# A change to a kernel

A Trainium2 kernel in raw Bass. Each change is traced through the code before it is run; then its result is given, and at the end why.

## The inputs

From the reference program:

~~~python
kernel_name = 'mk_vit_tower_cls_d1_tok_img1024_r4_d35e48'
~~~

The reference program's inputs, by name, type and shape:

~~~text
x: float32 [4, 512, 256, 4]
cls_tok: float32 [1, 1, 256]
L0_tok_W0: float32 [512, 256]
L0_tok_W1: float32 [512, 256]
L0_tok_Wo: float32 [256, 512]
L0_attn_Wq1: float32 [256, 256]
L0_attn_Wq2: float32 [256, 256]
L0_attn_Wk1: float32 [256, 256]
L0_attn_Wk2: float32 [256, 256]
L0_attn_Wv: float32 [256, 512]
L0_attn_Wc: float32 [512, 256]
L0_attn_lq1: float32 [16, 16]
L0_attn_lk1: float32 [16, 16]
L0_attn_lq2: float32 [16, 16]
L0_attn_lk2: float32 [16, 16]
L0_ffn_router_w: float32 [64, 256]
L0_ffn_correction_bias: float32 [64]
L0_ffn_up_w: float32 [64, 256, 128]
L0_ffn_down_w: float32 [64, 128, 256]
L0_ffn_shared_up_w: float32 [256, 512]
L0_ffn_shared_down_w: float32 [512, 256]
~~~

## The kernel

This version passes the check below. Parts that the changes do not touch are left out, as marked.

~~~python
from contextlib import ExitStack
import math
import concourse.bass as bass
from concourse import mybir
ALU = mybir.AluOpType
ACT = mybir.ActivationFunctionType
F32 = mybir.dt.float32
BF16 = mybir.dt.bfloat16
F32R = mybir.dt.float32r
AX_X = mybir.AxisListType.X
LN_EPS = 1e-05
LAMBDA_INIT = 0.8 - 0.6 * math.exp(-0.3 * (2 - 1))
ROUTE_SCALE = 2.5
MASKED = -1.0e30
def wait(eng, sem, value):
    if not (isinstance(value, int) and value <= 0):
        eng.wait_ge(sem, value)
def vit_layer(nc, x, cls_tok, W0, W1, Wo, Wq1, Wq2, Wk1, Wk2, Wv, Wc, lq1, lk1, lq2, lk2,
              router_w, correction_bias, up_w, down_w, shared_up_w, shared_down_w, out):
    B, S, D, E = x.shape
# ... lines 21 to 25 left out
    H = lq1.shape[0]
    HS = lq1.shape[1]
    VD = 2 * HS
    HG = P // (2 * HS)
    NG = H // HG
    XT = S // P
    NQ = S // P
    NR = NQ + 1
    rn = [P] * NQ + [T - S]
    N = B * T
    NT = -(-N // P)
    tn = [min(P, N - P * t) for t in range(NT)]
    NX = up_w.shape[0]
    I = up_w.shape[2]
# ... lines 40 to 51 left out
    with ExitStack() as ctx:
# ... lines 53 to 61 left out
        sel = sb("sel", [P, 2, 2, HG, P], F32R)
        which = sb("which", [P, HG, 2])
        blk = sb("blk", [P, NG, TC])
        qblk = sb("qblk", [P, 2, NG * TC + P - TC], F32R)
# ... lines 66 to 69 left out
        neg_half = sb("neg_half", [P, HG * NQ])
# ... lines 71 to 80 left out
        wq = sb("wq", [P, DC, NG * P])
        wk = sb("wk", [P, DC, NG * P])
# ... lines 83 to 92 left out
        xh = sb("xh", [P, 2, D])
        xt = sb("xt", [P, DC, T])
        qs = sb("qs", [P, 2, NG, T + 1], F32R)
        ks = sb("ks", [P, 2, NG, T + 1], F32R)
# ... lines 97 to 106 left out
        yraw = sb("yraw", [P, HG * NQ, VD])
        ytail = sb("ytail", [1, H, VD])
        y = sb("y", [P, HG * NQ, VD])
        ysum = sb("ysum", [P, 2, HG * NQ])
        ysq = sb("ysq", [P, HG * NQ, VD])
        yrs = sb("yrs", [P, HG * NQ])
        yn = sb("yn", [P, NR, H * VD])
        yt = sb("yt", [P, 2, H * VD // P, P])
# ... lines 115 to 118 left out
        lt = sb("lt", [TC, 1])
        lt2 = sb("lt2", [H, 1])
        rt = sb("rt", [H, 2])
        ct = sb("ct", [H, 1])
        att_tail = sb("att_tail", [P, NR * H])
        tm = sb("tm", [H, H * VD])
        names = """consts_in wtok_in wattn_in x_in pool_const dve_const setup lam_exp wt_ps wt_even wt_odd
            x_ps x_sb gu_ps gate_sb hid_sb to_ps h_sb st_sb mv_sb veps_sb rs_sb xh_sb xht_ps xht_sb
            qk_ps hi_sb lo_sb qkt_ps qkt_hi qkt_lo qblk_sb v_ps v_sb rp_ps rpq_sb rpk_sb
            ts_ps tmax_sb texp_sb tcopy_sb tstep tatt_sb tt_ps tt_sb tv_ps tm_sb ty_ps ty_sb
            s_ps max_sb exp_sb coef_sb att_sb att_ps attt_even attt_odd pv_ps y_sb
            nstep yc_sb ysq_sb yvar_sb yrs_sb yrs_scaled yn_sb yt_ps yt_sb pc_ps pc_sb h_out o_out""".split()
        sems = {n: sem(n) for n in names}
        (consts_in, wtok_in, wattn_in, x_in, pool_const, dve_const, setup, lam_exp, wt_ps, wt_even, wt_odd,
         x_ps, x_sb, gu_ps, gate_sb, hid_sb, to_ps, h_sb, st_sb, mv_sb, veps_sb, rs_sb, xh_sb, xht_ps, xht_sb,
         qk_ps, hi_sb, lo_sb, qkt_ps, qkt_hi, qkt_lo, qblk_sb, v_ps, v_sb, rp_ps, rpq_sb, rpk_sb,
         ts_ps, tmax_sb, texp_sb, tcopy_sb, tstep, tatt_sb, tt_ps, tt_sb, tv_ps, tm_sb, ty_ps, ty_sb,
         s_ps, max_sb, exp_sb, coef_sb, att_sb, att_ps, attt_even, attt_odd, pv_ps, y_sb,
         nstep, yc_sb, ysq_sb, yvar_sb, yrs_sb, yrs_scaled, yn_sb, yt_ps, yt_sb, pc_ps, pc_sb, h_out, o_out
         ) = (sems[n] for n in names)
        TP = 4
        YB = 6
        BG = 7
        SLOTS = H * NQ
        GU = 2 * EC
# ... lines 144 to 150 stand in the diff
        w1_raw = flat[:, EC * D:2 * EC * D].rearrange("p (c d) -> p c d", c=EC)
        wo_raw = flat[:, 2 * EC * D:2 * EC * D + DC * DE].rearrange("p (c d) -> p c d", c=DC)
        wt_jobs = []
        for raw, dst in ((w0_raw, w0t), (w1_raw, w1t)):
            for d in range(DC):
                for e in range(EC):
                    wt_jobs.append((raw[:, e, d * P:(d + 1) * P], dst[:, d, e * P:(e + 1) * P]))
        for e in range(EC):
            for d in range(DC):
                wt_jobs.append((wo_raw[:, d, e * P:(e + 1) * P], wot[:, e, d * P:(d + 1) * P]))
        def token_pieces():
            return ([("x", c) for c in range(DC)] + [("gu", k) for k in range(GU)] + [("to", i) for i in range(NR)]
                    + [("xh", i) for i in range(NR)] + [("qkt", 0)])
        projection_pieces = [("yt", 0)]
        for i in range(NR):
            projection_pieces += ([("yt", i + 1)] if i + 1 < NR else []) + [("pc", i)]
        def schedule(first, last):
            at = [[] for _ in range(2 * (last_slot + 1))]
# ... lines 169 to 198 stand in the diff
            return at
        prologue = ([(k, i, 0) for k, i in token_pieces()] + [("qk", j, 0) for j in range(2 * NG)]
                    + [("rp", 0, 0), ("rp", 1, 0)])
        plan = schedule(False, False)
        slot_of = {piece: k // 2 for k, at_k in enumerate(plan) for piece in at_k}
        last_piece = [piece for at_k in plan for piece in at_k][-1]
        centre_slot = [slot_of[("ty", 0, 0)] + 1] + [NQ * HG * k + L_PV for k in range(1, NG)]
        norm_rows = [slot_of[("xh", i, 1)] - 1 for i in range(NR)]
        def bank_of(k):
            return {(0, 1): 1, (1, 1): 3}.get((k // 2 % NQ, k % 2), BG) if k < 2 * SLOTS else BG
        def score_view(i):
            nk, k = P * (i + 1), 2 * (i % 2)
            if 2 * nk <= 512:
                return ps[:, k, :].rearrange("p (m n) -> p m n", m=2)[:, :, 0:nk]
            return ps[:, k:k + 2, 0:nk]
        def left(kind, i, t):
            return {"x": (x_sb, t * DC + (i + 1)), "gu": (hid_sb, t * GU + (i + 1)), "to": (h_sb, t * NR + (i + 1)),
                    "xh": (xht_sb, t * NR + (i + 1)), "qk": (lo_sb, t * (2 * NG) + (i + 1)), "qkt": (qkt_lo, t + 1),
                    "v": (v_sb, t * NR + (i + 1)), "tt": (tt_sb, t + 1), "tv": (tm_sb, t + 1), "ty": (ty_sb, t + 1),
                    "rp": ((rpq_sb, rpk_sb)[i % 2], t * H + (i // 2 + 1)),
                    "yt": (yt_sb, t * NR + (i + 1)), "pc": (pc_sb, t * NR + (i + 1))}[kind]
        block = ctx.enter_context(nc.Block())
        def load_x(sp, b):
# ... lines 222 to 231 stand in the diff
            for w, dst in (((Wq1, Wq2), wq), ((Wk1, Wk2), wk)):
                for m in range(2):
                    for c in range(DC):
                        sp.dma_start(dst[:, c, :].rearrange("p (j m k) -> p j m k", m=2, k=HS)[:, :, m, :],
                                     w[m][c * P:(c + 1) * P, :].rearrange("p (j k) -> p j k", k=HS)
                                     ).then_inc(wattn_in, 16)
            sp.dma_start(wv[:, :, :], Wv.rearrange("(c p) d -> p c d", p=P)).then_inc(wattn_in, 16)
            sp.dma_start(wc[:, :, :], Wc.rearrange("(c p) d -> p c d", p=P)).then_inc(wattn_in, 16)
            def store(b, ready, src, dst, done):
                for i in range(NR):
                    sp.wait_ge(ready, b * NR + (i + 1))
                    sp.dma_start(dst[bass.ds(b * T + P * i, rn[i]), :], src[0:rn[i], i, :]).then_inc(done, 16)
            sp.wait_ge(x_ps, DC)
            load_x(sp, 1)
            store(0, h_sb, h, h_dram, h_out)
            sp.wait_ge(x_ps, 2 * DC)
            load_x(sp, 2)
            store(1, h_sb, h, h_dram, h_out)
            with sp.Fori(1, B - 2) as b:
                sp.wait_ge(x_ps, b * DC + 2 * DC)
                load_x(sp, b + 2)
                store(b - 1, pc_sb, o, o_dram, o_out)
                store(b + 1, h_sb, h, h_dram, h_out)
            store(B - 3, pc_sb, o, o_dram, o_out)
            store(B - 1, h_sb, h, h_dram, h_out)
            store(B - 2, pc_sb, o, o_dram, o_out)
            store(B - 1, pc_sb, o, o_dram, o_out)
            sp.wait_ge(h_out, 16 * NR * B)
            sp.wait_ge(o_out, 16 * NR * B)
        @block.gpsimd
        def _(pool):
            nc.gpsimd.memset(ident[:, :], 0.0).then_inc(pool_const, 1)
            nc.gpsimd.memset(causal[:, :], 0.0).then_inc(pool_const, 1)
            nc.gpsimd.memset(first_row[:, :], 0.0).then_inc(pool_const, 1)
            nc.gpsimd.memset(own_head[:, :], 1.0).then_inc(pool_const, 1)
            nc.gpsimd.memset(neg_half[:, :], -0.5).then_inc(pool_const, 1)
            nc.gpsimd.memset(eps[:, :], LN_EPS).then_inc(pool_const, 1)
            nc.gpsimd.memset(ones[:, :], 1.0).then_inc(pool_const, 1)
            pool.wait_ge(pool_const, 7)
            nc.gpsimd.affine_select(out=ident[:, :], in_=ident[:, :], compare_op=ALU.not_equal, fill=1.0,
                                    base=0, pattern=[[-1, P]], channel_multiplier=1).then_inc(pool_const, 1)
            nc.gpsimd.affine_select(out=causal[:, :], in_=causal[:, :], compare_op=ALU.is_ge, fill=MASKED,
                                    base=0, pattern=[[-1, P]], channel_multiplier=1).then_inc(pool_const, 1)
            nc.gpsimd.affine_select(out=own_head[:, :], in_=own_head[:, :], compare_op=ALU.is_ge, fill=0.0,
                                    base=0, pattern=[[1, H * VD]], channel_multiplier=-VD).then_inc(pool_const, 1)
            pool.wait_ge(pool_const, 10)
            nc.gpsimd.affine_select(out=own_head[:, :], in_=own_head[:, :], compare_op=ALU.is_ge, fill=0.0,
                                    base=VD - 1, pattern=[[-1, H * VD]], channel_multiplier=VD
                                    ).then_inc(pool_const, 1)
            nc.gpsimd.tensor_copy(identb[:, :], ident[:, :]).then_inc(pool_const, 1)
            nc.gpsimd.memset(first_row[0:1, 0:1], 1.0).then_inc(pool_const, 1)
            def norm_scale(t):
                wait(pool, mv_sb, t * NR + NR)
                nc.gpsimd.tensor_tensor(rs[:, :], mv[:, :, 1], eps[:, :], ALU.add).then_inc(veps_sb, 1)
                pool.wait_ge(veps_sb, t + 1)
                nc.gpsimd.tensor_tensor(rs[:, :], rs[:, :], neg_half[:, 0:NR], ALU.pow).then_inc(rs_sb, 1)
            def head_scale(b, k):
                m = 1 if k == 0 else P
                pool.wait_ge(yc_sb, b * NN + (k + 1))
                nc.gpsimd.tensor_tensor(ysq[0:m, :, :], y[0:m, :, :], y[0:m, :, :], ALU.mult).then_inc(ysq_sb, 1)
                pool.wait_ge(yvar_sb, b * NN + (k + 1))
                nc.gpsimd.tensor_tensor(yrs[0:m, :], ysum[0:m, 1, :], neg_half[0:m, :], ALU.pow).then_inc(yrs_sb, 1)
            def batch(b, first, last):
                if not first:
                    head_scale(b - 1, NG)
                todo = [(centre_slot[k], k) for k in range(NG)]
                if not last:
                    todo.append((slot_of[("to", NR - 1, 1)], None))
                for _, k in sorted(todo, key=lambda e: e[0]):
                    if k is None:
                        norm_scale(b + 1)
                    else:
                        head_scale(b, k)
            norm_scale(0)
            batch(0, True, False)
            with pool.Fori(1, B - 1) as b:
                batch(b, False, False)
            batch(B - 1, False, True)
            head_scale(B - 1, NG)
        @block.scalar
        def _(act):
            act.wait_ge(dve_const, 6)
            nc.scalar.activation(lam_s[:, :, :], lam_s[:, :, :], ACT.Exp).then_inc(lam_exp, 1)
            for n, (_, dst) in enumerate(wt_jobs):
                if n % 2 == 0:
                    act.wait_ge(wt_ps, n + 1)
                    nc.scalar.copy(dst, ps[:, n % 8, 0:P]).then_inc(wt_even, 1)
            def piece(kind, i, t, bank):
                src = ps[:, bank, :]
                if kind == "x":
                    act.wait_ge(x_ps, t * DC + (i + 1))
                    wait(act, gu_ps, t * GU)
                    nc.scalar.copy(xt_tok[:, i, :], src).then_inc(x_sb, 1)
                elif kind == "gu":
                    act.wait_ge(gu_ps, t * GU + (i + 1))
                    wait(act, hid_sb, t * GU + max(i - 1, 0))
                    nc.scalar.activation(gate[:, i % 2, :], src[:, 0:S // 2], ACT.Relu).then_inc(gate_sb, 1)
                elif kind == "xh":
                    act.wait_ge(xht_ps, t * NR + (i + 1))
                    wait(act, v_ps, t * NR)
                    nc.scalar.copy(xt[:, :, P * i:P * i + rn[i]],
                                   src[:, 0:DC * rn[i]].rearrange("p (c n) -> p c n", c=DC)).then_inc(xht_sb, 1)
                elif kind == "qk":
                    g = i // 2
                    act.wait_ge(qk_ps, t * (2 * NG) + (i + 1))
                    wait(act, rp_ps, t * (2 * H) - 2 * H + 2 * HG * (g + 1))
# ... lines 338 to 340 left out
                elif kind == "qkt":
                    act.wait_ge(qkt_ps, t + 1)
                    wait(act, ts_ps, t)
                    nc.scalar.activation(qs[:, 0, :, S:T].rearrange("p g n -> p (g n)"), src[:, 0:NG], ACT.Copy,
                                         scale=HS ** -0.5)
                    nc.scalar.activation(ks[:, 0, :, S:T].rearrange("p g n -> p (g n)"), src[:, NG:2 * NG], ACT.Copy
                                         ).then_inc(qkt_hi, 1)
                elif kind == "v":
                    m = rn[i]
                    act.wait_ge(v_ps, t * NR + (i + 1))
                    wait(act, pv_ps, t * SLOTS)
                    wait(act, tv_ps, t)
                    nc.scalar.copy(v[0:m, i, :], src[0:m, :]).then_inc(v_sb, 1)
                elif kind == "rp" and i % 2 == 0:
                    n = i // 2
                    act.wait_ge(rp_ps, t * (2 * H) + (i + 1))
                    wait(act, s_ps, t * SLOTS + NQ * (n - 1))
# ... lines 358 to 361 left out
                elif kind == "yt":
                    act.wait_ge(yt_ps, t * NR + (i + 1))
                    nc.scalar.copy(yt[:, i % 2, :, 0:rn[i]],
                                   src[:, 0:H * VD // P * rn[i]].rearrange("p (c n) -> p c n", n=rn[i])
                                   ).then_inc(yt_sb, 1)
                elif kind == "pc":
                    act.wait_ge(pc_ps, t * NR + (i + 1))
                    nc.scalar.copy(o[0:rn[i], i, :], src[0:rn[i], 0:D]).then_inc(pc_sb, 1)
            def tail_exp(b):
                act.wait_ge(tmax_sb, b + 1)
                wait(act, tatt_sb, b)
                nc.scalar.activation(pt[:, :], ps[0:TC, 0:2, :].rearrange("p k n -> p (k n)")[:, 0:T], ACT.Exp,
                                     bias=negt[:, 0:1], accum_out=lt[:, 0:1]).then_inc(texp_sb, 1)
                act.wait_ge(texp_sb, b + 1)
                wait(act, tt_ps, b)
                nc.scalar.copy(pt2[:, :], pt[2 * HS:3 * HS, :])
                nc.scalar.copy(lt2[:, :], lt[2 * HS:3 * HS, :]).then_inc(tcopy_sb, 1)
            def batch(b, first, last):
                at = schedule(first, last)
                for s in range(last_slot + 1):
                    c = s - L_TURN - 1
                    if c >= 0 and c < SLOTS and c % 2 == 1:
                        i = c % NQ
                        act.wait_ge(att_ps, b * SLOTS + (c + 1))
                        wait(act, pv_ps, b * SLOTS + max(c - NQ + 1, 0))
                        nc.scalar.copy(att_t[:, po[i]:po[i + 1]], ps[:, TP + 1, 0:P * (i + 1)]).then_inc(attt_odd, 1)
                    for kind, i, dt in at[2 * s]:
                        piece(kind, i, b + dt, bank_of(2 * s))
                    if s == SLOTS // 2 and not first:
                        act.wait_ge(o_out, b * (NR * 16))
                    if s < SLOTS:
                        n, i = divmod(s, NQ)
                        nk = P * (i + 1)
                        act.wait_ge(max_sb, b * SLOTS + (s + 1))
                        wait(act, att_ps, b * SLOTS + (s - 2 * NQ + 1 if n >= 2 else 0))
                        for m in range(2):
                            e = nc.scalar.activation(pr[:, n % 2, m, po[i]:po[i] + nk], score_view(i)[:, m, :],
# ... lines 399 to 405 stand in the diff
            for k, (kind, i, t) in enumerate(prologue):
                piece(kind, i, t, k % 4)
            tail_exp(0)
            batch(0, True, False)
# ... lines 410 to 417 stand in the diff
            nc.vector.memset(hid_tok[:, :, 0:1], 0.0).then_inc(dve_const, 1)
            nc.vector.memset(sel[:, :, :, :, :].bitcast(F32), 0.0).then_inc(setup, 1)
            nc.vector.memset(blk[:, :, :], 0.0).then_inc(setup, 1)
            nc.vector.memset(q4[:, :, :, :].bitcast(F32), 0.0).then_inc(dve_const, 1)
            nc.vector.memset(qblk[:, :, :].bitcast(F32), 0.0).then_inc(setup, 1)
            nc.vector.memset(qs[:, :, :, T:T + 1].bitcast(F32), 0.0).then_inc(dve_const, 1)
            nc.vector.memset(ks[:, :, :, T:T + 1].bitcast(F32), 0.0).then_inc(dve_const, 1)
            dve.wait_ge(consts_in, 5 * 16)
            nc.vector.tensor_tensor(lam_in[:, 0:2, :, :], lam_in[:, 0:4:2, :, :], lam_in[:, 1:4:2, :, :], ALU.mult
                                    ).then_inc(setup, 1)
            dve.wait_ge(setup, 4)
            nc.vector.tensor_reduce(lam_s[:, :, :], lam_in[:, 0:2, :, :], AX_X, ALU.add).then_inc(dve_const, 1)
            dve.wait_ge(pool_const, 13)
            nc.vector.tensor_reduce(which[:, :, :], ident[:, :].rearrange("p (j m d) -> p j m d", m=2, d=HS), AX_X,
                                    ALU.add).then_inc(setup, 1)
            for qk, places in enumerate((((0, 1), (2, 3)), ((0, 2), (1, 3)))):
                for part in range(2):
                    for j in range(HG):
                        for c in places[part]:
                            cp = nc.vector.tensor_copy(
                                sel[:, qk, part, j, :].rearrange("p (m c d) -> p m c d", m=2, d=HS)[:, :, c, :],
                                ident[:, 2 * HS * j:2 * HS * (j + 1)].rearrange("p (m d) -> p m d", m=2))
            cp.then_inc(setup, 1)
            dve.wait_ge(setup, 6)
            for g in range(NG):
                for m in range(2):
                    cp = nc.vector.tensor_copy(blk[:, g, 2 * HS * m + HG * g:2 * HS * m + HG * (g + 1)],
# ... lines 445 to 454 left out
            for n, (_, dst) in enumerate(wt_jobs):
# ... lines 456 to 459 left out
            def piece(kind, i, t, bank):
                src = ps[:, bank, :]
                if kind == "gu":
                    c, half = divmod(i, 2)
                    dve.wait_ge(gate_sb, t * GU + (i + 1))
                    wait(dve, to_ps, t * NR)
                    nc.vector.tensor_tensor(hid_tok[:, c, 1 + S // 2 * half:1 + S // 2 * (half + 1)], gate[:, i % 2, :],
                                            src[:, S // 2:S], ALU.mult).then_inc(hid_sb, 1)
                elif kind == "to":
                    m = rn[i]
                    dve.wait_ge(to_ps, t * NR + (i + 1))
                    wait(dve, h_out, t * (NR * 16))
# ... lines 472 to 479 left out
                elif kind == "qk":
                    g = i // 2
                    dst = (qs, ks)[i % 2]
                    dve.wait_ge(hi_sb, t * (2 * NG) + (i + 1))
# ... lines 484 to 486 left out
                elif kind == "qkt":
                    dve.wait_ge(qkt_hi, t + 1)
                    for dst, a, sc in ((qs, 0, HS ** -0.5), (ks, NG, 1.0)):
                        lo = nc.vector.scalar_tensor_tensor(
                            out=dst[:, 1, :, S:T].rearrange("p g n -> p (g n)"), in0=src[:, a:a + NG], scalar=sc,
# ... lines 492 to 495 left out
                    for part in range(2):
                        for g in range(NG):
# ... lines 498 to 500 left out
                elif kind == "rp" and i % 2 == 1:
                    n = i // 2
                    dve.wait_ge(rp_ps, t * (2 * H) + (i + 1))
                    wait(dve, s_ps, t * SLOTS + NQ * (n - 1))
                    nc.vector.tensor_copy(k4[:, n % 2, :], src).then_inc(rpk_sb, 1)
                elif kind == "tt":
# ... lines 507 to 509 left out
                elif kind == "tv":
                    dve.wait_ge(tv_ps, t + 1)
                    nc.vector.tensor_tensor(tm[:, :], own_head[:, :], src[0:H, :], ALU.mult).then_inc(tm_sb, 1)
                elif kind == "ty":
# ... lines 514 to 516 left out
            def normalise(t, i):
                m = rn[i]
                dve.wait_ge(rs_sb, t + 1)
                wait(dve, xht_ps, t * NR + max(i - 1, 0))
                nc.vector.tensor_scalar(xh[0:m, i % 2, :], h[0:m, i, :], mv[0:m, i, 0:1], rs[0:m, i:i + 1],
# ... lines 522 to 524 left out
                nc.vector.tensor_reduce(negt[:, :], ps[0:TC, 0:2, :].rearrange("p k n -> p (k n)")[:, 0:T], AX_X,
                                        ALU.max, negate=True).then_inc(tmax_sb, 1)
            def tail_combine(b):
                dve.wait_ge(tcopy_sb, b + 1)
                nc.vector.reciprocal(rt[:, 0:1], lt[0:H, :]).then_inc(tstep, 1)
                nc.vector.reciprocal(rt[:, 1:2], lt2[:, :]).then_inc(tstep, 1)
                dve.wait_ge(tstep, b * 4 + 2)
                nc.vector.tensor_tensor(ct[:, :], rt[:, 1:2], neg_lam_col[:, :], ALU.mult).then_inc(tstep, 1)
                dve.wait_ge(tstep, b * 4 + 3)
                nc.vector.tensor_scalar(pt2[:, :], pt2[:, :], ct[:, 0:1], None, ALU.mult).then_inc(tstep, 1)
                dve.wait_ge(tstep, b * 4 + 4)
                nc.vector.scalar_tensor_tensor(out=pt2[:, :], in0=pt[0:H, :], scalar=rt[:, 0:1], in1=pt2[:, :],
                                               op0=ALU.mult, op1=ALU.add).then_inc(tatt_sb, 1)
            def coefs(b, n):
                dve.wait_ge(exp_sb, b * SLOTS + NQ * (n + 1))
                nc.vector.reciprocal(rc[:, n % 2, :, :], lsum[:, n % 2, :, :]).then_inc(coef_sb, 1)
                dve.wait_ge(coef_sb, b * (2 * H) + (2 * n + 1))
                nc.vector.scalar_tensor_tensor(out=coef[:, n % 2, :], in0=lsum[:, n % 2, 0, :],
                                               scalar=neg_lam[:, n:n + 1], in1=rc[:, n % 2, 1, :], op0=ALU.mult,
                                               op1=ALU.mult).then_inc(coef_sb, 1)
                dve.wait_ge(coef_sb, b * (2 * H) + (2 * n + 2))
            def take_y(b, n):
                dve.wait_ge(pv_ps, b * SLOTS + NQ * (n + 1))
                nc.vector.tensor_tensor(yraw[:, NQ * (n % HG):NQ * (n % HG + 1), :],
                                        ps[:, YB, 0:NQ * VD].rearrange("p (i d) -> p i d", d=VD),
                                        rc[:, n % 2, 0, :].unsqueeze(2).to_broadcast([P, NQ, VD]), ALU.mult
                                        ).then_inc(y_sb, 1)
            def centre(b, k):
                m = 1 if k == 0 else P
                c = b * (3 * NN) + 3 * k
                if k:
                    dve.wait_ge(y_sb, b * H + HG * k)
                else:
                    dve.wait_ge(ty_sb, b + 1)
                src = yraw if k else ytail
                nc.vector.tensor_reduce(ysum[0:m, 0, :], src[0:m, :, :], AX_X, ALU.add).then_inc(nstep, 1)
                dve.wait_ge(nstep, c + 1)
                nc.vector.tensor_scalar(ysum[0:m, 0, :], ysum[0:m, 0, :], 1.0 / VD, None, ALU.mult).then_inc(nstep, 1)
                dve.wait_ge(nstep, c + 2)
                nc.vector.tensor_tensor(y[0:m, :, :], src[0:m, :, :],
                                        ysum[0:m, 0, :].unsqueeze(2).to_broadcast([m, HG * NQ, VD]), ALU.subtract
                                        ).then_inc(yc_sb, 1)
            def spread(b, k):
                m = 1 if k == 0 else P
                c = b * (3 * NN) + 3 * k
                dve.wait_ge(ysq_sb, b * NN + (k + 1))
                nc.vector.tensor_reduce(ysum[0:m, 1, :], ysq[0:m, :, :], AX_X, ALU.add).then_inc(nstep, 1)
                dve.wait_ge(nstep, c + 3)
                nc.vector.tensor_scalar(ysum[0:m, 1, :], ysum[0:m, 1, :], 1.0 / VD, LN_EPS, ALU.mult, ALU.add
                                        ).then_inc(yvar_sb, 1)
            def scale_y(b, k):
                m = 1 if k == 0 else P
                dve.wait_ge(yrs_sb, b * NN + (k + 1))
                nc.vector.tensor_scalar(yrs[0:m, :], yrs[0:m, :], 1.0 - LAMBDA_INIT, None, ALU.mult
                                        ).then_inc(yrs_scaled, 1)
                dve.wait_ge(yrs_scaled, b * NN + (k + 1))
                if k == 0:
                    wait(dve, yt_ps, b * NR)
                    nc.vector.tensor_tensor(yn[0:1, NQ, :].rearrange("p (h d) -> p h d", d=VD), y[0:1, :, :],
                                            yrs[0:1, :].unsqueeze(2).to_broadcast([1, HG * NQ, VD]), ALU.mult
                                            ).then_inc(yn_sb, 1)
                    return
                for j in range(HG):
                    hd = HG * (k - 1) + j
                    last = nc.vector.tensor_tensor(
                        yn[:, 0:NQ, VD * hd:VD * (hd + 1)], y[:, NQ * j:NQ * (j + 1), :],
                        yrs[:, NQ * j:NQ * (j + 1)].unsqueeze(2).to_broadcast([P, NQ, VD]), ALU.mult)
                last.then_inc(yn_sb, 1)
            def batch(b, first, last):
                at = schedule(first, last)
                for s in range(last_slot + 1):
                    c = s - L_TURN - 1
                    if c >= 0 and c < SLOTS and c % 2 == 0:
                        i = c % NQ
                        dve.wait_ge(att_ps, b * SLOTS + (c + 1))
                        wait(dve, pv_ps, b * SLOTS + max(c - NQ + 1, 0))
                        nc.vector.tensor_copy(att_t[:, po[i]:po[i + 1]], ps[:, TP, 0:P * (i + 1)]
                                              ).then_inc(attt_even, 1)
                    if s < SLOTS:
                        n, i = divmod(s, NQ)
                        dve.wait_ge(s_ps, b * SLOTS + (s + 1))
                        nc.vector.tensor_reduce(negm[:, n % 2, i, :], score_view(i), AX_X, ALU.max, negate=True
                                                ).then_inc(max_sb, 1)
                    for kind, i, dt in at[2 * s]:
                        piece(kind, i, b + dt, bank_of(2 * s))
                    c = s - L_ATT
                    if c >= 0 and c < SLOTS:
                        n, i = divmod(c, NQ)
                        if i == 0:
                            coefs(b, n)
                        cut = slice(po[i], po[i + 1])
                        nc.vector.scalar_tensor_tensor(out=pr[:, n % 2, 0, cut], in0=pr[:, n % 2, 1, cut],
# ... lines 617 to 625 stand in the diff
                    if s >= L_PV + NQ - 1 and (s - L_PV) % NQ == NQ - 1:
                        take_y(b, (s - L_PV) // NQ)
                    if not last:
                        for i in range(NR):
                            if norm_rows[i] == s:
                                normalise(b + 1, i)
                    if not first:
                        if s == 0:
                            centre(b - 1, NG)
                        if s == 1:
                            spread(b - 1, NG)
                        if s == NORM_Y - 1:
                            scale_y(b - 1, NG)
                    for k in range(NG):
                        if s == centre_slot[k]:
                            centre(b, k)
                        if s == centre_slot[k] + 1:
                            spread(b, k)
                        if s == centre_slot[k] + 3:
                            scale_y(b, k)
            for k, (kind, i, t) in enumerate(prologue):
                if kind == "xh":
                    normalise(t, i)
                piece(kind, i, t, k % 4)
            tail_max(0)
            tail_combine(0)
            batch(0, True, False)
            with dve.Fori(1, B - 1) as b:
                batch(b, False, False)
            batch(B - 1, False, True)
            centre(B - 1, NG)
            spread(B - 1, NG)
            scale_y(B - 1, NG)
        @block.tensor
        def _(pe):
# ... lines 661 to 663 left out
            for n, (raw, _) in enumerate(wt_jobs):
# ... lines 665 to 673 left out
            def piece(kind, i, t, bank):
# ... lines 675 to 681 left out
                elif kind == "gu":
                    c, half = divmod(i, 2)
                    cols = slice(S // 2 * half, S // 2 * (half + 1))
                    pe.wait_ge(x_sb, t * DC + DC)
                    for k, w in enumerate((w0t, w1t)):
# ... lines 687 to 690 left out
                elif kind == "to":
# ... lines 692 to 700 left out
                elif kind == "xh":
# ... lines 702 to 705 left out
                    for c in range(DC):
                        last = nc.tensor.transpose(dst[:, c * m:(c + 1) * m], xh[0:m, i % 2, c * P:(c + 1) * P],
                                                   ident[0:m, 0:m])
                    last.then_inc(xht_ps, 1)
                elif kind == "qk":
# ... lines 711 to 717 left out
                elif kind == "qkt":
                    pe.wait_ge(xht_sb, t * NR + NR)
                    for j in range(2 * NG):
                        w, g = ((wq, wk)[j // NG], j % NG)
# ... lines 722 to 731 left out
                elif kind == "rp":
                    n, qk = divmod(i, 2)
                    g, j = divmod(n, HG)
                    src = (qs, ks)[qk]
                    pe.wait_ge(lo_sb, t * (2 * NG) + (2 * g + qk + 1))
                    for part in range(2):
                        last = nc.tensor.matmul(dst, sel[:, qk, part, j, :], src[:, part, g, 0:S],
                                                start=(part == 0), stop=(part == 1))
                    last.then_inc(rp_ps, 1)
                elif kind == "tt":
# ... lines 742 to 747 left out
                elif kind == "tv":
# ... lines 749 to 754 left out
                elif kind == "ty":
# ... lines 756 to 758 left out
                elif kind == "yt":
                    m = rn[i]
                    pe.wait_ge(yn_sb, t * NN + NN)
# ... lines 762 to 766 left out
                    last.then_inc(yt_ps, 1)
                elif kind == "pc":
                    m = rn[i]
                    pe.wait_ge(yt_sb, t * NR + (i + 1))
                    for c in range(H * VD // P):
                        last = nc.tensor.matmul(dst[0:m, 0:D], yt[:, i % 2, c, 0:m], wc[:, c, :],
                                                start=(c == 0), stop=(c == H * VD // P - 1))
                    last.then_inc(pc_ps, 1)
            def tail_scores(b):
                wait(pe, exp_sb, b * SLOTS)
                pe.wait_ge(qblk_sb, b + 1)
                pe.wait_ge(lo_sb, b * (2 * NG) + 2 * NG)
                for a, z, bank in ((0, S, 0), (S, T + 1, 1)):
                    for g in range(NG):
                        for k in range(4):
                            last = nc.tensor.matmul(ps[:, bank, 0:z - a], qblk[:, k // 2, TC * g:TC * g + P],
                                                    ks[:, k % 2, g, a:z], start=(g == 0 and k == 0),
                                                    stop=(g == NG - 1 and k == 3))
# ... lines 785 to 792 left out
            def scores(b, s):
                n, i = divmod(s, NQ)
                nk = P * (i + 1)
                if s >= 2:
                    pe.wait_ge(exp_sb, b * SLOTS + (s - 1))
# ... lines 798 to 808 left out
                last.then_inc(s_ps, 1)
            def turn(b, c):
                n, i = divmod(c, NQ)
                pe.wait_ge(att_sb, b * SLOTS + (c + 1))
                wait(pe, attt_even if c % 2 == 0 else attt_odd, b * (SLOTS // 2) + c // 2)
                for j in range(i + 1):
                    last = nc.tensor.transpose(ps[:, TP + c % 2, P * j:P * (j + 1)],
                                               pr[:, n % 2, 0, po[i] + P * j:po[i] + P * (j + 1)], ident[:, :])
                last.then_inc(att_ps, 1)
            def values(b, c):
                n, i = divmod(c, NQ)
                pe.wait_ge(attt_even if c % 2 == 0 else attt_odd, b * (SLOTS // 2) + (c // 2 + 1))
                if n == 0:
                    pe.wait_ge(v_sb, b * NR + (i + 1))
                if i == 0:
                    wait(pe, y_sb, b * H + n)
                for j in range(i + 1):
                    last = nc.tensor.matmul(ps[:, YB, VD * i:VD * (i + 1)], att_t[:, po[i] + P * j:po[i] + P * (j + 1)],
                                            v[:, j, VD * n:VD * (n + 1)], start=(j == 0), stop=(j == i))
                last.then_inc(pv_ps, 1)
            def run(kind, i, b, dt, bank):
                bank_free(b, bank)
                before[bank] = (kind, i, dt)
                piece(kind, i, b + dt, bank)
            def batch(b, first, last):
                at = schedule(first, last)
# ... lines 835 to 841 stand in the diff
                    if s >= L_PV:
                        values(b, s - L_PV)
                    if s >= L_TURN and s - L_TURN < SLOTS:
                        turn(b, s - L_TURN)
                    for kind, i, dt in at[2 * s + 1]:
                        run(kind, i, b, dt, bank_of(2 * s + 1))
            for k, (kind, i, t) in enumerate(prologue):
                if k >= 4:
                    k2, i2, t2 = prologue[k - 4]
                    s2, v2 = left(k2, i2, t2)
                    pe.wait_ge(s2, v2)
                if kind == "qkt" and k:
                    pe.wait_ge(wattn_in, (2 * 2 * DC + 2) * 16)
                piece(kind, i, t, k % 4)
            for k2, i2, t2 in prologue[-4:]:
                s2, v2 = left(k2, i2, t2)
                pe.wait_ge(s2, v2)
            tail_scores(0)
            batch(0, True, False)
            kind, i, dt = last_piece
            with pe.Fori(1, B - 1) as b:
                before[BG] = (kind, i, dt - 1)
# ... lines 864 to 871 stand in the diff
        def sem(name):
            return ctx.enter_context(nc.semaphore(name))
        ps = ctx.enter_context(nc.psum_tensor("ps2", [P, 8, 512], F32))
        ident = sb("ident2", [P, P])
        half = sb("half", [P, NT])
        zeros = sb("zeros", [P, DC * I + D])
        lower = sb("lower", [P, G, G])
        bias = sb("bias", [P, NX])
        rw_raw = sb("rw_raw", [P, D])
        rw_t = sb("rw_t", [P, DC, NX])
        acc = sb("acc", [P, NT, D])
        oacc = sb("oacc", [P, NT, D])
        st6 = sb("st62", [P, NT, 6])
        mv = sb("mv2", [P, NT, 2])
        rs = sb("rs2", [P, NT])
        x2 = sb("x2", [P, 2, D])
        x2t = sb("x2t", [P, DC, N])
        score = sb("score", [P, NT, NX])
        sfc = sb("sfc", [P, NT, NX])
        eq = sb("eq", [P, NT, NX])
        rest = sb("rest", [P, NT, NX])
        g1 = sb("g1", [P, NT, G])
        g2 = sb("g2", [P, NT, G])
        gc = sb("gc", [P, NT, G])
        top8 = sb("top8", [P, NT, 8])
# ... lines 897 to 954 left out
        def _(sp):
            sp.dma_start(rw_raw[0:NX, :], router_w).then_inc(w_in, 16)
            sp.dma_start(bias[:, :], correction_bias.partition_broadcast(P)).then_inc(w_in, 16)
            sp.wait_ge(clear_sb, 1)
            for k, (a, z) in enumerate(chunks):
                for src, dst in ((h_dram, acc), (o_dram, oacc)):
                    sp.dma_start(dst[:, a:z, :], src[P * a:P * z, :].rearrange("(t p) d -> p t d", p=P)
                                 ).then_inc(h2_in[k], 16)
            if full < NT:
                for src, dst in ((h_dram, acc), (o_dram, oacc)):
                    sp.dma_start(dst[0:tn[full], full, :], src[P * full:N, :]).then_inc(h2_in[4], 16)
            for c in range(DC):
                sp.dma_start(wr[:, 0:NS, I * c:I * (c + 1)],
                             shared_up_w[P * c:P * (c + 1), :].rearrange("p (n i) -> p n i", i=I)
                             ).then_inc(shared_in, 16)
            sp.dma_start(wr[:, 0:NS, DC * I:WC], shared_down_w.rearrange("(n p) d -> p n d", p=P)
                         ).then_inc(shared_in, 16)
            def load_up(e, k):
                sp.dma_start(wr[:, NS + k, UPW].rearrange("p (c i) -> p c i", c=DC),
                             up_w[bass.ds(e, 1)].rearrange("a (c p) i -> p (a c) i", p=P)
                             ).then_inc(up_in[k], 16)
            def load_down(e, k):
                sp.dma_start(wr[:, NS + k, DNW], down_w[bass.ds(e, 1)].rearrange("a i d -> i (a d)")
# ... lines 978 to 981 left out
            with sp.Fori(0, NX // 2 - 1) as j:
                e = j * 2
                for k in range(2):
                    sp.wait_ge(upl_sb, e + (NS + k + 1))
                    load_up(e + (2 + k), k)
                    sp.wait_ge(downl_sb, e + (NS + k + 1))
                    load_down(e + (2 + k), k)
            for k, (a, z) in enumerate(chunks):
                sp.wait_ge(acc_sb, NE * NP)
                sp.dma_start(out_rows[P * a:P * z, :].rearrange("(t p) d -> p t d", p=P), acc[:, a:z, :]
                             ).then_inc(out_done, 16)
            if full < NT:
                sp.dma_start(out_rows[P * full:N, :], acc[0:tn[full], full, :]).then_inc(out_done, 16)
            sp.wait_ge(out_done, 16 * (len(chunks) + (full < NT)))
        @block.gpsimd
        def _(pool):
            nc.gpsimd.memset(ident[:, :], 0.0).then_inc(pool_c2, 1)
            nc.gpsimd.memset(half[:, :], -0.5).then_inc(pool_c2, 1)
# ... lines 1000 to 1006 left out
            for k in range(5):
# ... lines 1008 to 1014 left out
                nc.gpsimd.tensor_tensor(rs[:, a:z], rs[:, a:z], half[:, a:z], ALU.pow).then_inc(rs_sb, 1)
# ... lines 1016 to 1053 left out
        def _(act):
# ... lines 1055 to 1068 left out
            def expert(n, k):
# ... lines 1070 to 1076 left out
                for u in range(NU):
                    act.wait_ge(up_ps, n * NU + (u + 1))
                    wait(act, sq_sb, n * NU + max(u - 1, 0))
# ... lines 1080 to 1232 left out
        def _(pe):
# ... lines 1234 to 1259 left out
            def products(dst, pairs):
                for k, (w, x) in enumerate(pairs):
# ... lines 1262 to 1315 left out
def kernel(**inputs):
# ... lines 1317 to 1322 left out
    for name in _INS:
        a = _np.ascontiguousarray(inputs[name])
        arrays[f"in_{name}_dram"] = a
        args.append(nc.dram_tensor(f"in_{name}_dram", a.shape, _mybir.dt.from_np(a.dtype), kind="ExternalInput").ap())
    for i, (shape, dtype) in enumerate(_OUTS):
        dt = _mybir.dt.from_np(_np.dtype(dtype))
        args.append(nc.dram_tensor(f"out_{i}_dram", shape, dt, kind="ExternalOutput").ap())
# ... lines 1330 to 1333 left out
~~~

## The check

Each version is built for the chip and then run in the instruction-level simulator with its race detector on. The run must end, and the outputs must be finite and agree with the reference within bounds. A version can fail by a data race, a semaphore race, a deadlock, NaN or inf, wrong values, a read of memory that it has not written, or a refusal by the build. The simulator fills memory that was never written with NaN and refuses most reads of bytes that still belong to an earlier tile.

## Change 1, to the kernel above

~~~diff
--- before.py
+++ after.py
@@ -144,7 +144,8 @@
         NN = NG + 1
         L_ATT, L_TURN, L_PV = NQ, NQ + 1, NQ + 3
         last_slot = SLOTS - 1 + L_PV
-        MORE = lambda n: n < 4 or n % 2 == 0
+        TAIL_SLOT = SLOTS + NQ - 1
+        PACE = 0.9
         NORM_Y = 3
         flat = pr[:, :, :, :].rearrange("p a b n -> p (a b n)")
         w0_raw = flat[:, 0:EC * D].rearrange("p (c d) -> p c d", c=EC)
@@ -169,30 +170,28 @@
             for n in range(1, H):
                 at[2 * (NQ * n - 3) + 1].append(("rp", 2 * n, 0))
                 at[2 * (NQ * n - 2)].append(("rp", 2 * n + 1, 0))
-            free = []
-            for sl in range(SLOTS):
-                i = sl % NQ
-                free += {0: [2 * sl, 2 * sl + 1], 1: [2 * sl], 2: [2 * sl + 1] if MORE(sl // NQ) else [], 3: []}[i]
-            def place(kind, i, t, not_before=0):
-                while free[0] < not_before:
-                    free.pop(0)
+            free = [2 * sl + half for sl in range(TAIL_SLOT) for half in range(2)
+                    if (sl % NQ, half) in ((0, 0), (0, 1), (1, 0), (2, 1), (3, 0)) and (sl < SLOTS or half == 1)]
+            todo = [("v", i, 0, 4, 0) for i in range(NQ)]
+            todo += [(kind, i, -1, {"yt": 1, "pc": 4}[kind], 2 * NORM_Y) for kind, i in projection_pieces]
+            todo += [("v", NQ, 0, 4, 0), ("tt", 0, 0, 2, 0), ("tv", 0, 0, 10, 0), ("ty", 0, 0, 2, 0)]
+            todo += [(kind, i, 1, {"x": 1, "gu": 4, "to": 4, "xh": 1, "qkt": 15}[kind], 0)
+                     for kind, i in token_pieces()]
+            todo += [("qk", j, 1, 4, 2 * (NQ * (HG * (j // 2 + 1) - 1) - 1)) for j in range(2 * NG)]
+            total = sum(job[3] for job in todo)
+            done = 0
+            stats_from = 0
+            for kind, i, t, share, first_half in todo:
+                if kind == "xh":
+                    first_half = stats_from + 2 * NQ
+                pace = PACE * 2 * TAIL_SLOT * done / total
+                k = min(f for f in free if f >= max(first_half, pace))
+                free = [f for f in free if f > k]
+                done += share
+                if kind == "to":
+                    stats_from = k
                 if not (first and t < 0) and not (last and t > 0):
-                    at[free[0]].append((kind, i, t))
-                free.pop(0)
-            for i in range(NQ):
-                place("v", i, 0)
-            for kind, i in projection_pieces:
-                place(kind, i, -1, 2 * NORM_Y)
-            place("v", NQ, 0)
-            for kind in ("tt", "tv", "ty"):
-                place(kind, 0, 0)
-            for kind, i in token_pieces():
-                if kind == "xh" and i == 0:
-                    place(kind, i, 1, free[0] + 2 * NQ)
-                else:
-                    place(kind, i, 1)
-            for j in range(2 * NG):
-                place("qk", j, 1, 2 * (NQ * (HG * (j // 2 + 1) - 1) - 1))
+                    at[k].append((kind, i, t))
             if not last:
                 at[2 * SLOTS].append(("rp", 0, 1))
                 at[2 * SLOTS + 2].append(("rp", 1, 1))
@@ -222,10 +221,10 @@
             sp.dma_start(xraw[:, :, :], x[b].rearrange("(t p) d e -> p t (d e)", p=P)).then_inc(x_in, 16)
         @block.sync
         def _(sp):
-            load_x(sp, 0)
             sp.dma_start(w0_raw, W0.rearrange("(c p) d -> p c d", p=P)).then_inc(wtok_in, 16)
             sp.dma_start(w1_raw, W1.rearrange("(c p) d -> p c d", p=P)).then_inc(wtok_in, 16)
             sp.dma_start(wo_raw, Wo.rearrange("(c p) d -> p c d", p=P)).then_inc(wtok_in, 16)
+            load_x(sp, 0)
             for k, w in enumerate((lq1, lk1, lq2, lk2)):
                 sp.dma_start(lam_in[:, k, :, :], w.partition_broadcast(P)).then_inc(consts_in, 16)
             sp.dma_start(cls_row[0:1, :], cls_tok.rearrange("a b d -> (a b) d")).then_inc(consts_in, 16)
@@ -399,7 +398,7 @@
                                                      ACT.Exp, bias=negm[:, n % 2, i, m:m + 1],
                                                      accum_out=lsum[:, n % 2, m, i:i + 1])
                         e.then_inc(exp_sb, 1)
-                    if s == SLOTS + 1 and not last:
+                    if s == TAIL_SLOT + 1 and not last:
                         tail_exp(b + 1)
                     for kind, i, dt in at[2 * s + 1]:
                         piece(kind, i, b + dt, bank_of(2 * s + 1))
@@ -410,8 +409,8 @@
             with act.Fori(1, B - 1) as b:
                 batch(b, False, False)
             batch(B - 1, False, True)
-            for kind, i in projection_pieces:
-                piece(kind, i, B - 1, BG)
+            for k, (kind, i) in enumerate(projection_pieces):
+                piece(kind, i, B - 1, k % 4)
         @block.vector
         def _(dve):
             nc.vector.memset(mv[:, :, :], 1.0).then_inc(dve_const, 1)
@@ -617,9 +616,9 @@
                                                        scalar=coef[:, n % 2, i:i + 1], in1=pr[:, n % 2, 0, cut],
                                                        op0=ALU.mult, op1=ALU.add).then_inc(att_sb, 1)
                     if not last:
-                        if s == SLOTS:
+                        if s == TAIL_SLOT:
                             tail_max(b + 1)
-                        if s == SLOTS + 2:
+                        if s == TAIL_SLOT + 2:
                             tail_combine(b + 1)
                     for kind, i, dt in at[2 * s + 1]:
                         piece(kind, i, b + dt, bank_of(2 * s + 1))
@@ -835,7 +834,7 @@
                 for s in range(last_slot + 1):
                     if s < SLOTS:
                         scores(b, s)
-                    if s == SLOTS and not last:
+                    if s == TAIL_SLOT and not last:
                         tail_scores(b + 1)
                     for kind, i, dt in at[2 * s]:
                         run(kind, i, b, dt, bank_of(2 * s))
@@ -864,8 +863,8 @@
                 batch(b, False, False)
             before[BG] = (kind, i, dt - 1)
             batch(B - 1, False, True)
-            for kind, i in projection_pieces:
-                run(kind, i, B - 1, 0, BG)
+            for k, (kind, i) in enumerate(projection_pieces):
+                run(kind, i, B - 1, 0, k % 4)
     with ExitStack() as ctx:
         def sb(name, shape, dt=F32):
             return ctx.enter_context(nc.sbuf_tensor(name, shape, dt))
~~~

### Trace

**Step 1. Hunks in order.**
- Constants: `MORE` goes; `TAIL_SLOT = SLOTS + NQ - 1` and `PACE = 0.9` arrive.
- `schedule`: `place` over a dense free list becomes a paced list. It moves v, yt, pc, tt, tv, ty, x, gu, to, xh, qkt and qk, hence their PSUM banks (1 or `BG`=7) and everything derived from `slot_of`: `centre_slot`, `norm_rows`, Pool order.
- sync: `load_x(sp, 0)` moves after three weight loads (`x_in`, `wtok_in`).
- scalar: `tail_exp` moves to TAIL_SLOT+1; final projections use banks k % 4.
- vector: `tail_max` moves to TAIL_SLOT, `tail_combine` to TAIL_SLOT+2.
- tensor: `tail_scores` moves to TAIL_SLOT; final `run` uses banks k % 4.

**Step 2. Sizes.** `score_view` uses two banks of at most 512 columns, and the old free list handled i = 0..3, so NQ=4 and NR=5. `ytail` is [1,H,VD] and is combined with `ysum[0:1,0,:]` of HG*NQ, so H=4·HG. `lt2` [H,1] is copied from `lt[2*HS:3*HS]`, so H=HS. With HG=128/(2·HS) this gives HS=16, H=16, HG=4, NG=4, VD=32. Then SLOTS=64, L_PV=7, last_slot=70, TAIL_SLOT=67, NN=5. The lines defining DC and EC are left out.

**Step 3. Free list.** Per four slots the halves are (0,0),(0,1),(1,0),(2,1),(3,0): 0,1,2,5,6, then 8,9,10,13,14, and so on. Beyond slot 63 only 129 and 133 remain. The rp pieces hold (1,1) and (2,0), plus 128 and 130, so no half gets two pieces. Bank 1 is used only at (0,1), where slot 0's scores occupy bank 0 alone. This closes by `bank_of`.

**Step 4. Tail move.** `tail_scores(b + 1)` at slot 67 writes banks 0 and 1 after `wait(pe, exp_sb, b * SLOTS)`, which for b+1 covers all 64 exps. `bank_of` gives BG for k ≥ 128, so no piece enters banks 0 or 1 late. The sequence of max at 67, exp at 68 and combine at 69 fits last_slot 70. It also needs every qk of b+1; the last free half is 133, in slot 66. Closed.

**Step 5. xh and normalise.** `stats_from + 2 * NQ` puts xh at least four slots after the last `to`, so `normalise` falls at least three slots after it. Pool sorts `norm_scale` among the head_scales by slot. A head_scale at or before the `to` slot needs only spread at the next slot, which precedes normalise. No cycle there.

**Step 6. centre_slot.** `centre_slot = [slot_of[("ty", 0, 0)] + 1] + [NQ * HG * k + L_PV ...]` is ty+1, then 23, 39, 55. Each k runs centre at c, spread at c+1 and scale_y at c+3 on the single buffers y, ysum, ysq and yrs. Does k=0 finish before k=1 starts at slot 23? That requires ty+1+3 ≤ 23, so ty at slot 19 or earlier.

In the old code: v take 0,1,2,5; ten projections from half 6 take 8,9,10,13,16,17,18,21,24,25; then v 26, tt 29, tv 32, ty 33. That is slot 16: centre 17, scale 20, clear of 23.

**Step 7. New slot of ty.** Work done before ty: v 4·4=16, yt 5·1 + pc 5·4 = 25, v 4, tt 2, tv 10, sum 57. Remaining: ty 2, x DC, gu 4·2·EC, to 20, xh 5, qkt 15, qk 32. The total is 131 + DC + 8·EC. The pace is 0.9·134·57/total = 6874/total. To land at half 38 (slot 19) or before, the total must be at least 181, so DC + 8·EC ≥ 50.

Bounds on DC and EC: the weight staging in `flat` needs 2·EC·D + DC·DE elements. With DE = 128·EC that is 384·DC·EC, inside pr, whose size by the `po` cuts is 2·2·1280 = 5120; hence DC·EC ≤ 13. The share table reads like matmul work. v and qk (DC matmuls of 512 columns) have share 4, while tv, apparently five matmuls of 512, has 10, so DC=2. gu (2·DC matmuls of 256) at 4 agrees; `to`, EC matmuls of D=256, at 4 gives EC=4. qkt, 8·DC=16 small matmuls, has 15.

With DC=2 and EC=4, total=165 and the pace is 41.7. The first free half at or above it is 42, slot 21. EC=5 gives 39.7, half 40, slot 20. EC ≤ 3 is later still, as is DC=4 with EC ≤ 3. Only EC=6 at DC=2 would just fit (37.98, half 38), and a share of 4 for `to` speaks against it.

**Step 8. Running slots 22 to 25 of batch 0, ty at slot 21.**
- Slot 22: `centre(0,0)` writes ysum row 0 and y[0:1]; yc_sb=1. `take_y(0,3)` also ran here, giving y_sb=4.
- Pool: head_scale(0,0) writes ysq[0:1], ysq_sb=1.
- Slot 23: `spread(0,0)` raises yvar_sb to 1. Then k=1 in the same loop: `centre(0,1)` waits `y_sb` ≥ 4, already met, and rewrites `y[0:m, :, :]` with m=128, row 0 included; yc_sb=2. The nstep waits 3 and 4 are met in order, so nothing hangs.
- Pool: pow of k=0 writes yrs[0:1], yrs_sb=1; then head_scale(0,1) writes ysq, ysq_sb=2.
- Slot 24: `spread(0,1)` raises yvar_sb to 2. That releases Pool's `tensor_tensor(yrs[0:m, :], ysum[0:m, 1, :], ...)` with m=128.
- Slot 25: `scale_y(0,0)` waits only `dve.wait_ge(yrs_sb, b * NN + (k + 1))`, value 1, long since met. It reads and writes yrs[0:1] on VectorE while Pool's k=1 pow may be writing the same row.

Does anything order these two? Pool waits for yvar_sb 2, posted before scale_y(0,0); VectorE waits for yrs_sb 1, posted by the earlier pow. Neither waits for the other. The Trainium skill's overview states that engines are independent and synchronize only through semaphores, so the two accesses to yrs row 0 race. With EC=5 the slots become 21, 22 and 24: scale_y(0,0) follows spread(0,1) in slot 24, because k=0 comes first in the loop, then spread(0,1). There the y overwrite at slot 23 still stands, giving wrong values.

**Step 9. Values.** Apart from the race, `yn[0:1, NQ, ...]` multiplies y[0:1], which centre(0,1) replaced with head-group data of query row 0. The tail row is wrong as well.

**Step 10. Rest, briefly.** The sync reorder keeps its own waits: `x_in` and `wtok_in` are separate semaphores. The final projections on banks 0..3 follow the last scores; `run` calls `bank_free`, whose body is left out, so no finding rests there.

**Step 11. Weighing.** Pacing pushes ty into slot 21, so the k=0 normalisation overlaps k=1 on single buffers. The unordered yrs accesses of Pool and VectorE come first and do not depend on values; the overwritten y would give wrong values afterwards. The uncertainty is the unseen EC. The forecast is a data race in batch 0.

Verdict before the run: it fails with a data race (chance of passing: 12 in 100).

### Result

The version failed with a data race.

~~~text
RaceCondition: Single-core race (core 0)
WRITE(yrs) without proper synchronization with prior op WRITE(yrs) which is DVE instruction #218, but this WRITE is only synchronized with DVE instructions through #215.
Prior Instruction I-2515 : DVE TensorScalarPtr wait:S[yrs_sb]>=1 out=[dt.float32@yrs_set:[[16, 1], [1, 16]]] in=[dt.float32@yrs_set:[[16, 1], [1, 16]], 0.6444909324090307] op0=AluOpType.mult reverse0=False op1=AluOpType.bypass reverse1=False apply_transpose=False is_tensor_scalar_addr=False is_scalar_tensor_tensor=False is_tensor_tensor_scan=False negate_second_output=False  update:S[yrs_scaled]++1
Current Instruction I-198 :  PL TensorTensor wait:S[yvar_sb]>=2 out=[dt.float32@yrs_set:[[16, 128], [1, 16]]] in=[dt.float32@ysum_set+16:[[32, 128], [1, 16]], dt.float32@neg_half_set:[[16, 128], [1, 16]]] op=AluOpType.pow  update:S[yrs_sb]++1
~~~

## Trying a fix

Step 8 found it: DVE #218 is scale_y(0,0), waiting yrs_sb>=1; I-198 is Pool's k=1 pow, waiting yvar_sb>=2 and synchronized only through #215. The share 10 charged before ty delays it; a repair must bring ty to slot 19 or earlier.

~~~diff
--- before.py
+++ after.py
@@ -175,5 +175,5 @@
             todo = [("v", i, 0, 4, 0) for i in range(NQ)]
             todo += [(kind, i, -1, {"yt": 1, "pc": 4}[kind], 2 * NORM_Y) for kind, i in projection_pieces]
-            todo += [("v", NQ, 0, 4, 0), ("tt", 0, 0, 2, 0), ("tv", 0, 0, 10, 0), ("ty", 0, 0, 2, 0)]
+            todo += [("v", NQ, 0, 4, 0), ("tt", 0, 0, 2, 0), ("tv", 0, 0, 2, 0), ("ty", 0, 0, 10, 0)]
             todo += [(kind, i, 1, {"x": 1, "gu": 4, "to": 4, "xh": 1, "qkt": 15}[kind], 0)
                      for kind, i in token_pieces()]
~~~

With the inferred total 165, ty's pace becomes 120.6·49/165 = 35.8; tv holds half 37, so ty takes 38, slot 19. Centre, spread and scale_y fall at 20, 21 and 23, and k=0 precedes k=1 in the loop. The shares still sum to 12, so later pieces stay put. Risks are the inferred DC and EC, tv and ty in adjacent halves, and a fault hidden in the tail move or the final banks, whose bank_free is unseen. Chance of passing: 70 in 100.

The patched version passed the check.

The pass is consistent with ty at slot 19; the inferred total 165 was not printed, and the version was not run on a chip. It cures the race by finishing k=0 first, and gives up tv's share of 10 as a measure of its work. "must bring ty to slot 19 or earlier" is too strong: separate buffers for the k=0 job would also do. Moving that job after group 1's would need its counts changed too, because the waits on `nstep` and `yc_sb` count k=0 before k=1. `centre_slot` still lacks a guard.

## Why change 1 failed

The deciding rule is in the Trainium skill's overview: engines are unsynchronized except through semaphores. Before the change, ty's slot let the k=0 job finish before group 1's began.

A chip is harmed too: by VectorE's program order `centre(0,1)` replaces `y[0:1]` before `scale_y(0,0)` reads it (not run to the output). The earlier ty removes that fault as well.

The trace in hindsight. Step 8 decided it and named the very pair. One clause there is false: for EC=5, "scale_y(0,0) follows spread(0,1) in slot 24"; k=0 comes first in the loop, so the scale precedes the spread and no such yrs race would arise in that case. Step 7's DC=2 and EC=4 rest on left-out lines and a reading of the shares. The message supports slot 21: DVE #215 to #218 leaves room for slot 25's max reduction and attention combine, then the scale. It rules out slot 20, where the scale comes before `yvar_sb`=2. Step 9's second fault, the overwritten y, is absent from the patched version if ty is at slot 19: `scale_y(0,0)` then precedes `centre(0,1)` in slot 23.

To carry over. When a change to a schedule moves one stage whose slot sets the start of a multi-slot job on single buffers, recompute that start and check that the job ends before the next job on the same buffers begins, or that program order and waits keep every pair of conflicting accesses in the right order.
